# Sharing the evacuation of projected queries between ScalarE and VectorE in the 16-head cross attention

A Trainium2 kernel in raw Bass, reviewed for correctness before it was run.

## The reference

~~~python
import numpy as np
import jax
import jax.numpy as jnp
def _softmax(x, axis=-1):
    return jax.nn.softmax(x, axis=axis)
def _gelu(x):
    return jax.nn.gelu(x, approximate=True)
def _silu(x):
    return jax.nn.silu(x)
def _sigmoid(x):
    return jax.nn.sigmoid(x)
def _layernorm(x, axis=-1, eps=1e-05):
    m = jnp.mean(x, axis=axis, keepdims=True)
    v = jnp.var(x, axis=axis, keepdims=True)
    return (x - m) / jnp.sqrt(v + eps)
def _scatter_add(tgt, idx, src, axis=0):
    return tgt.at[idx].add(src)
def _segment_sum(src, seg, n):
    return jax.ops.segment_sum(src, seg, n)
kernel_name = 'mk_xattn_ffn_d2_seqx_r4_0bff32'
def setup_inputs(seed: int=0):
    np.random.seed(seed)
    _w = jnp.asarray
    def _rec_inputs():
        import jax
        import jax.numpy as jnp
        _rk = jax.random.key(seed)
        x = -0.000125 + 0.9999 * jax.random.normal(jax.random.fold_in(_rk, 1), (8, 512, 256), jnp.float32)
        _lenS = 512 - jax.random.randint(jax.random.fold_in(_rk, 7), (8,), 0, max(1, 512 // 4) + 1, jnp.int32)
        _lenS2 = 1024 - jax.random.randint(jax.random.fold_in(_rk, 8), (8,), 0, max(1, 1024 // 4) + 1, jnp.int32)
        _ctx_2048P = jax.random.normal(jax.random.fold_in(_rk, 11), (8, 16, 512), jnp.float32)
        _ctx_2048c = jax.random.dirichlet(jax.random.fold_in(_rk, 511), 0.3 * jnp.ones((16,), jnp.float32), (8, 1024))
        _ctx_2048t = jnp.einsum('bsk,bkd->bsd', _ctx_2048c, _ctx_2048P)
        _ctx_2048t = _ctx_2048t * jax.lax.rsqrt(jnp.mean(jnp.square(_ctx_2048t)) + 1e-12) * 0.953939
        ctx_2048 = -1.39393e-06 + 0.999914 * (_ctx_2048t + 0.3 * jax.random.normal(jax.random.fold_in(_rk, 611), (8, 1024, 512), jnp.float32))
        _validS = jnp.arange(512)[None, :] < _lenS[:, None]
        _validS2 = jnp.arange(1024)[None, :] < _lenS2[:, None]
        _causal = jnp.tril(jnp.ones((512, 512), dtype=bool))
        mask_BxS2_ik0 = jnp.where(jnp.broadcast_to(_validS2[:, :], (8, 1024)), 0, 1).astype(jnp.int32)
        return (x, ctx_2048, mask_BxS2_ik0)
    x, ctx_2048, mask_BxS2_ik0 = _rec_inputs()
    def _L0_xattn_setup():
        import jax, jax.numpy as jnp
        import numpy as np
        B, N, DIM = (8, 1024, 256)
        M, CTX = (64, 512)
        HEADS, DH = (16, 64)
        INNER = HEADS * DH
        EPS = 1e-06
        def _split_heads(t):
            b, n, _ = t.shape
            return t.reshape(b, n, HEADS, DH).transpose(0, 2, 1, 3)
        key = jax.random.key(seed)
        ks = jax.random.split(key, 6)
        x = jax.random.normal(ks[0], (B, N, DIM), dtype=jnp.float32)
        context = jax.random.normal(ks[1], (B, M, CTX), dtype=jnp.float32)
        Wq = jax.random.normal(ks[2], (DIM, INNER), dtype=jnp.float32) / np.sqrt(DIM)
        Wkv = jax.random.normal(ks[3], (CTX, 2 * INNER), dtype=jnp.float32) / np.sqrt(CTX)
        null_kv = jax.random.normal(ks[4], (2, DH), dtype=jnp.float32) / np.sqrt(2.0)
        Wout = jax.random.normal(ks[5], (INNER, DIM), dtype=jnp.float32) / np.sqrt(INNER)
        ln_scale = jnp.ones((DIM,), dtype=jnp.float32)
        ln_bias = jnp.zeros((DIM,), dtype=jnp.float32)
        return {'x': x, 'context': context, 'Wq': Wq, 'Wkv': Wkv, 'null_kv': null_kv, 'Wout': Wout, 'ln_scale': ln_scale, 'ln_bias': ln_bias}
    _L0_xattn_all = _L0_xattn_setup()
    _L0_xattn_in = {k: v for k, v in _L0_xattn_all.items() if k in ('Wq', 'Wkv', 'null_kv', 'Wout', 'ln_scale', 'ln_bias')}
    del _L0_xattn_all
    def _L0_ffn_setup():
        import jax, jax.numpy as jnp
        import numpy as np
        HIDDEN = 256
        INNER = 1024
        def _weight_quant(w):
            scale = 1.0 / jnp.clip(jnp.mean(jnp.abs(w)), 1e-05)
            wq = jnp.clip(jnp.round(w * scale), -1.0, 1.0) / scale
            return w + jax.lax.stop_gradient(wq - w)
        def _act_quant(x):
            scale = 127.0 / jnp.clip(jnp.max(jnp.abs(x), axis=-1, keepdims=True), 1e-05)
            xq = jnp.clip(jnp.round(x * scale), -128.0, 127.0) / scale
            return x + jax.lax.stop_gradient(xq - x)
        def _bitlinear(x, w):
            return jnp.einsum('bsi,oi->bso', _act_quant(x), _weight_quant(w))
        key = jax.random.key(seed)
        k0, k1, k2, k3 = jax.random.split(key, 4)
        x = jax.random.normal(k0, (4, 512, HIDDEN), dtype=jnp.float32)
        w_gate = jax.random.normal(k1, (INNER, HIDDEN), dtype=jnp.float32) / np.sqrt(HIDDEN)
        w_up = jax.random.normal(k2, (INNER, HIDDEN), dtype=jnp.float32) / np.sqrt(HIDDEN)
        w_down = jax.random.normal(k3, (HIDDEN, INNER), dtype=jnp.float32) / np.sqrt(INNER)
        return {'x': x, 'w_gate': w_gate, 'w_up': w_up, 'w_down': w_down}
    _L0_ffn_all = _L0_ffn_setup()
    _L0_ffn_in = {k: v for k, v in _L0_ffn_all.items() if k in ('w_gate', 'w_up', 'w_down')}
    del _L0_ffn_all
    def _L1_xattn_setup():
        import jax, jax.numpy as jnp
        import numpy as np
        UNITS = 256
        NUM_HEADS = 8
        def _split_heads(x, n):
            B, S, D = x.shape
            return x.reshape(B, S, n, D // n).transpose(0, 2, 1, 3)
        key = jax.random.key(seed)
        k1, k2, k3 = jax.random.split(key, 3)
        B, S = (8, 256)
        memory = jax.random.normal(k1, (B, S, 2 * UNITS), dtype=jnp.float32)
        query = jax.random.normal(k2, (B, S, UNITS), dtype=jnp.float32)
        seq_mask = jax.random.randint(k3, (B, S), 0, 2, dtype=jnp.int32)
        b = jnp.zeros((1,), dtype=jnp.float32)
        return {'memory': memory, 'query': query, 'seq_mask': seq_mask, 'b': b}
    _L1_xattn_all = _L1_xattn_setup()
    _L1_xattn_in = {k: v for k, v in _L1_xattn_all.items() if k in ('b',)}
    del _L1_xattn_all
    def _L1_ffn_setup():
        import jax, jax.numpy as jnp
        import numpy as np
        N_EMBD = 256
        N_STATE = 1024
        key = jax.random.key(seed)
        k_x, k_w1, k_b1, k_w2, k_b2 = jax.random.split(key, 5)
        x = jax.random.normal(k_x, (4, 512, N_EMBD), dtype=jnp.float32)
        w1 = jax.random.normal(k_w1, (N_EMBD, N_STATE), dtype=jnp.float32) * (1.0 / np.sqrt(N_EMBD))
        b1 = jax.random.normal(k_b1, (N_STATE,), dtype=jnp.float32) * 0.02
        w2 = jax.random.normal(k_w2, (N_STATE, N_EMBD), dtype=jnp.float32) * (1.0 / np.sqrt(N_STATE))
        b2 = jax.random.normal(k_b2, (N_EMBD,), dtype=jnp.float32) * 0.02
        return {'x': x, 'w1': w1, 'b1': b1, 'w2': w2, 'b2': b2}
    _L1_ffn_all = _L1_ffn_setup()
    _L1_ffn_in = {k: v for k, v in _L1_ffn_all.items() if k in ('w1', 'b1', 'w2', 'b2')}
    del _L1_ffn_all
    return {'x': x, 'ctx_2048': ctx_2048, 'mask_BxS2_ik0': mask_BxS2_ik0, 'L0_xattn_Wq': _L0_xattn_in['Wq'], 'L0_xattn_Wkv': _L0_xattn_in['Wkv'], 'L0_xattn_null_kv': _L0_xattn_in['null_kv'], 'L0_xattn_Wout': _L0_xattn_in['Wout'], 'L0_xattn_ln_scale': _L0_xattn_in['ln_scale'], 'L0_xattn_ln_bias': _L0_xattn_in['ln_bias'], 'L0_ffn_w_gate': _L0_ffn_in['w_gate'], 'L0_ffn_w_up': _L0_ffn_in['w_up'], 'L0_ffn_w_down': _L0_ffn_in['w_down'], 'L1_xattn_b': _L1_xattn_in['b'], 'L1_ffn_w1': _L1_ffn_in['w1'], 'L1_ffn_b1': _L1_ffn_in['b1'], 'L1_ffn_w2': _L1_ffn_in['w2'], 'L1_ffn_b2': _L1_ffn_in['b2']}
def reference(x, ctx_2048, mask_BxS2_ik0, L0_xattn_Wq, L0_xattn_Wkv, L0_xattn_null_kv, L0_xattn_Wout, L0_xattn_ln_scale, L0_xattn_ln_bias, L0_ffn_w_gate, L0_ffn_w_up, L0_ffn_w_down, L1_xattn_b, L1_ffn_w1, L1_ffn_b1, L1_ffn_w2, L1_ffn_b2):
    import jax
    import jax.numpy as jnp
    def _L0_xattn_ref(x, context, Wq, Wkv, null_kv, Wout, ln_scale, ln_bias):
        import jax, jax.numpy as jnp
        import numpy as np
        B, N, DIM = (8, 1024, 256)
        M, CTX = (64, 512)
        HEADS, DH = (16, 64)
        INNER = HEADS * DH
        EPS = 1e-06
        def _split_heads(t):
            b, n, _ = t.shape
            return t.reshape(b, n, HEADS, DH).transpose(0, 2, 1, 3)
        scale = DH ** (-0.5)
        b = x.shape[0]
        q = _split_heads(jnp.einsum('bnd,df->bnf', x, Wq))
        kv = jnp.einsum('bmc,cf->bmf', context, Wkv)
        k, v = jnp.split(kv, 2, axis=-1)
        k, v = (_split_heads(k), _split_heads(v))
        nk = jnp.broadcast_to(null_kv[0], (b, HEADS, 1, DH))
        nv = jnp.broadcast_to(null_kv[1], (b, HEADS, 1, DH))
        k = jnp.concatenate((nk, k), axis=-2)
        v = jnp.concatenate((nv, v), axis=-2)
        q = q * scale
        sim = jnp.einsum('bhid,bhjd->bhij', q, k)
        attn = jax.nn.softmax(sim, axis=-1)
        out = jnp.einsum('bhij,bhjd->bhid', attn, v)
        out = out.transpose(0, 2, 1, 3).reshape(b, -1, INNER)
        out = jnp.einsum('bnf,fd->bnd', out, Wout)
        mu = jnp.mean(out, axis=-1, keepdims=True)
        var = jnp.var(out, axis=-1, keepdims=True)
        out = (out - mu) * jax.lax.rsqrt(var + EPS) * ln_scale + ln_bias
        return out
    def _L0_ffn_ref(x, w_gate, w_up, w_down):
        import jax, jax.numpy as jnp
        import numpy as np
        HIDDEN = 256
        INNER = 1024
        def _weight_quant(w):
            scale = 1.0 / jnp.clip(jnp.mean(jnp.abs(w)), 1e-05)
            wq = jnp.clip(jnp.round(w * scale), -1.0, 1.0) / scale
            return w + jax.lax.stop_gradient(wq - w)
        def _act_quant(x):
            scale = 127.0 / jnp.clip(jnp.max(jnp.abs(x), axis=-1, keepdims=True), 1e-05)
            xq = jnp.clip(jnp.round(x * scale), -128.0, 127.0) / scale
            return x + jax.lax.stop_gradient(xq - x)
        def _bitlinear(x, w):
            return jnp.einsum('bsi,oi->bso', _act_quant(x), _weight_quant(w))
        gate = jax.nn.silu(_bitlinear(x, w_gate))
        up = _bitlinear(x, w_up)
        return _bitlinear(gate * up, w_down)
    def _L1_xattn_ref(memory, query, seq_mask, b):
        import jax, jax.numpy as jnp
        import numpy as np
        UNITS = 256
        NUM_HEADS = 8
        def _split_heads(x, n):
            B, S, D = x.shape
            return x.reshape(B, S, n, D // n).transpose(0, 2, 1, 3)
        H = NUM_HEADS
        depth = UNITS // H
        Q = _split_heads(query, H) * depth ** (-0.5)
        k_mem, v_mem = jnp.split(memory, 2, axis=2)
        K = _split_heads(k_mem, H)
        V = _split_heads(v_mem, H)
        logits = jnp.einsum('bhqd,bhkd->bhqk', Q, K) + b[0]
        mask = seq_mask.astype(jnp.float32)[:, None, None, :]
        logits = logits + -1e+30 * (1.0 - mask)
        weights = jax.nn.softmax(logits, axis=-1)
        out = jnp.einsum('bhqk,bhkd->bhqd', weights, V)
        B, _, S, _ = out.shape
        return out.transpose(0, 2, 1, 3).reshape(B, S, UNITS)
    def _L1_ffn_ref(x, w1, b1, w2, b2):
        import jax, jax.numpy as jnp
        import numpy as np
        N_EMBD = 256
        N_STATE = 1024
        h = jax.nn.gelu(jnp.einsum('bse,eh->bsh', x, w1) + b1, approximate=False)
        return jnp.einsum('bsh,he->bse', h, w2) + b2
    x = x + _L0_xattn_ref(_layernorm(x, axis=-1), ctx_2048, L0_xattn_Wq, L0_xattn_Wkv, L0_xattn_null_kv, L0_xattn_Wout, L0_xattn_ln_scale, L0_xattn_ln_bias)
    x = x + _L0_ffn_ref(_layernorm(x, axis=-1), L0_ffn_w_gate, L0_ffn_w_up, L0_ffn_w_down)
    x = x + _L1_xattn_ref(ctx_2048, _layernorm(x, axis=-1), mask_BxS2_ik0, L1_xattn_b)
    x = x + _L1_ffn_ref(_layernorm(x, axis=-1), L1_ffn_w1, L1_ffn_b1, L1_ffn_w2, L1_ffn_b2)
    return x
_drawn_inputs = setup_inputs
def setup_inputs(seed=0):
    import zlib
    import numpy as np
    out = dict(_drawn_inputs(seed))
    spreads = {'L0_xattn_ln_scale': (1.0, 0.2), 'L0_xattn_ln_bias': (0.0, 0.1)}
    factors = {'L0_xattn_null_kv': 8.0, 'L1_ffn_b1': 7.191, 'L1_ffn_b2': 4.909}
    for name, (base, spread) in spreads.items():
        noise = np.random.default_rng([zlib.crc32(name.encode()), seed]).standard_normal(out[name].shape)
        drawn = base * np.exp(spread * noise) if base else spread * noise
        out[name] = jnp.asarray(drawn.astype(out[name].dtype))
    for name, factor in factors.items():
        out[name] = (out[name] * factor).astype(out[name].dtype)
    return out
~~~

## The kernel before

This version passed the check below.

Parts that the change does not touch are left out, as marked.

~~~python
from contextlib import ExitStack
import numpy as np
import concourse.bass as bass
from concourse import mybir
from concourse.alu_op_type import AluOpType as ALU
F32 = mybir.dt.float32
F32R = mybir.dt.float32r
BF16 = mybir.dt.bfloat16
I32 = mybir.dt.int32
ACT = mybir.ActivationFunctionType
AX_X = mybir.AxisListType.X
P = 128
D = 256
DC = D // P
S = 512
QT = S // P
M = 1024
MT = M // P
C = 512
CC = C // P
SLOT = 1024
HALF = S // 2
# ... lines 23 to 29 left out
def cross_attention_16(nc, batches, x, ctx, Wq, Wkv, null_kv, Wout, ln_scale, ln_bias, x1):
    HEADS, DH = 16, 64
    INNER = HEADS * DH
    PAIRS = HEADS // 2
    QUADS = PAIRS // 2
    STEPS = 8
    SCALE = DH ** -0.5
    EVEN = ["S2", "K0'", "S3", "K1'", "S4", "Q'", "S5", "V0", "S6", "V1", "S7", "S0'", "S1'"]
    ODD = ["S2", "K0'", "S3", "K1'", "S4", "Q'", "S5", "S6", "S7", "S0'", "S1'"]
    LAST = ["S2", "C0", "S3", "C1", "S4", "C2", "S5", "C3", "S6", "X", "S7", "K0'", "K1'", "Q'", "OUT", "S0'", "S1'"]
    FINAL = [n for n in LAST if n[0] == "S" and n[-1] != "'"] + ["OUT"]
    TURNED = ["C0", "C1", "C2", "C3", "X"]
    HEAD = ["C0", "C1", "C2", "C3", "X", "K0'", "K1'", "Q'", "S0'", "S1'"]
    BANK0 = PAIRS * (STEPS + 2) + 1
    PER_QUAD = len(EVEN) + len(ODD)
    PER_BATCH = (QUADS - 1) * PER_QUAD + len(EVEN) + len(LAST)
    assert PER_QUAD % 2 == 0 and PER_BATCH % 2 == 0
    class At:
# ... lines 48 to 73 left out
        def step(self, s):
            return self.b * (PAIRS * STEPS) + self.q * (2 * STEPS) + (self.odd * STEPS + s)
        def half(self, h):
            return self.b * (PAIRS * 2) + self.q * 4 + (2 * self.odd + h)
        def bank0(self, s):
# ... lines 79 to 81 left out
    def odd_offset(odd):
        return len(EVEN) if odd else 0
    def head_slot(name):
        n = HEAD.index(name)
        return n % 2, n // 2
# ... lines 87 to 100 left out
    with ExitStack() as es:
        def sb(name, shape, dt=F32):
            return es.enter_context(nc.sbuf_tensor("a_" + name, shape, dt))
        def sem(name):
            return es.enter_context(nc.semaphore("a_" + name))
# ... lines 106 to 133 left out
        rmat = sb("rmat", [P, 2, 2, 4, DH])
        p = [sb(f"probs{i}", [P, M]) for i in range(2)]
        pt = [sb(f"pt{i}", [P, 2, MT, HALF]) for i in range(2)]
        rb, tmp = sb("rb", [P, 2, HALF]), sb("tmp", [P, HALF])
        oT = sb("oT", [P, PAIRS, S])
        turned_raw = [q_raw[:, :, :].rearrange("p e m -> p (e m)"), k_raw[:, :]]
        wq_all, wq_null = [t[:, :, :, :].rearrange("p e k q -> p (e k q)")[:, 0:DC * INNER].rearrange(
            "p (c n) -> p c n", c=DC) for t in pt]
        yn, xo = xn, sb("xo", [P, QT, D])
        slot = [es.enter_context(nc.psum_tensor(f"a_slot{i}", [P, SLOT], F32)) for i in range(2)]
        tb = [es.enter_context(nc.psum_tensor(f"a_tb{i}", [P, 512], F32)) for i in range(2)]
        pv = [es.enter_context(nc.psum_tensor(f"a_pv{i}", [P, 512], F32)) for i in range(2)]
        const_loaded, ident_done, null_done = sem("const_loaded"), sem("ident_done"), sem("null_done")
        null_ready = sem("null_ready")
        x_loaded, ctx_loaded = sem("x_loaded"), [sem(f"ctx_loaded{i}") for i in range(2)]
        wk_loaded, wq_loaded, wv_loaded = sem("wk_loaded"), sem("wq_loaded"), sem("wv_loaded")
        wk_split, wq_split, wv_split = sem("wk_split"), sem("wq_split"), sem("wv_split")
        slot_full, slot_free = [sem(f"slot_full{i}") for i in range(2)], [sem(f"slot_free{i}") for i in range(2)]
        tb_full, tb_free = [sem(f"tb_full{i}") for i in range(2)], [sem(f"tb_free{i}") for i in range(2)]
        hi_done, lo_done = sem("hi_done"), sem("lo_done")
        xn_done, ln_chain, rstd_done = sem("xn_done"), [sem(f"ln_chain{i}") for i in "xy"], [sem(f"rstd_done{i}") for i in "xy"]
        r_loaded = sem("r_loaded")
        k_hi, k_lo, q_split = sem("k_hi"), sem("k_lo"), sem("q_split")
        max_done, bias_done = sem("max_done"), sem("bias_done")
        null_scored = sem("null_scored")
        z_done, p0_done, den_done, r_done = sem("z_done"), sem("p0_done"), sem("den_done"), sem("r_done")
        pv_done, tmp_done, norm_done = sem("pv_done"), sem("tmp_done"), sem("norm_done")
        yn_done, y_chain, x1_ready, x1_stored = sem("yn_done"), sem("y_chain"), sem("x1_ready"), sem("x1_stored")
        wk_dram = Wkv[:, 0:INNER].rearrange("(c p) n -> p c n", p=P)
        wv_dram = Wkv[:, INNER:2 * INNER].rearrange("(c p) n -> p c n", p=P)
        wq_dram = Wq.rearrange("(c p) n -> p c n", p=P)
        x_dram = x.rearrange("b (t p) d -> b p t d", p=P)
        x1_dram = x1.rearrange("b (t p) d -> b p t d", p=P)
        ctx_dram = ctx.rearrange("b (g t p) c -> b g p t c", p=P, t=2)
        block = es.enter_context(nc.Block())
        @block.sync
        def _(sp):
            def load_context(b, g):
                if not (isinstance(b, int) and b == 0 and g < 2):
                    sp.wait_ge(hi_done, b * 5 + (g - 2 if g < 2 else g - 1))
                sp.dma_start(ctx_in[g % 2][:, :, :], ctx_dram[bass.ds(b, 1), g].rearrange(
                    "o p t c -> (o p) t c")).then_inc(ctx_loaded[g % 2], 16)
            def load_x(dst, b, done):
                sp.dma_start(dst[:, :, :], x_dram[bass.ds(b, 1)].rearrange("o p t d -> (o p) t d")).then_inc(done, 16)
            def load_kq(pair, col):
                sp.wait_ge(wk_split, pair * 2)
                sp.dma_start(wk_raw[:, :, :], wk_dram[:, :, bass.ds(col, P)]).then_inc(wk_loaded, 16)
                sp.wait_ge(wq_split, pair * 2)
                sp.dma_start(wq_raw[:, :, :], wq_dram[:, :, bass.ds(col, P)]).then_inc(wq_loaded, 16)
# ... lines 183 to 197 left out
            for dst, src in ((wout[:, :, :], Wout.rearrange("(j p) d -> p j d", p=P)),
# ... lines 199 to 203 left out
                             (null_v[DH:P, :], null_kv[1].rearrange("(d o) -> d o", o=1))):
                sp.dma_start(dst, src).then_inc(const_loaded, 16)
            load_v(0, 0)
            load_kq(1, P)
# ... lines 208 to 228 left out
        def _(pool):
# ... lines 230 to 248 left out
            def split_kq(pair, par, k_slot, q_slot):
                pool.wait_ge(slot_free[k_slot[0]], k_slot[1] + 1)
                alone(pool)
                for e in range(2):
                    nc.gpsimd.tensor_scalar(kst[par][e][:, :], k_raw[:, :], 1.0, 0.0, ALU.mult, ALU.add
                                            ).then_inc(k_hi, 1)
                pool.wait_ge(slot_free[q_slot[0]], q_slot[1] + 1)
                alone(pool)
                split(q_raw[:, :, :], [t[:, :, :] for t in qs[par]], q_split, pair * 2)
            def write_hi(where, b, g):
                pool.wait_ge(slot_free[where[0]], where[1] + 1)
                alone(pool)
                dst = cT[0][:, :, g * 256:(g + 1) * 256] if g < 4 else xT[0][:, :, :]
# ... lines 262 to 306 left out
        def _(pe):
            def acquire(where):
                i, n = where
                pe.wait_ge(slot_free[i], n)
                return slot[i]
            def three(out, a, b, start, stop):
# ... lines 313 to 322 left out
            def x_slot(where, b):
# ... lines 324 to 328 left out
                mm.then_inc(slot_full[where[0]], 1)
            def keys(where, pair, n, turned=None):
                if n == 0:
                    pe.wait_ge(wk_split, pair * 2 + 2)
                    if turned is not None:
                        pe.wait_ge(lo_done, turned * 5 + 4)
                out = acquire(where)[:, 0:512]
                for c in range(CC):
                    mm = three(out, [w[:, c, :] for w in wk], [t[:, c, n * 512:(n + 1) * 512] for t in cT],
                               c == 0, c == CC - 1)
                mm.then_inc(slot_full[where[0]], 1)
            def queries(where, pair, turned=None):
                if turned is not None:
                    pe.wait_ge(lo_done, turned * 5 + 5)
                pe.wait_ge(wq_split, pair * 2 + 2)
                out = acquire(where)[:, 0:S]
# ... lines 345 to 364 left out
            def scores(where, pair, par, s):
                t, e = s // 2, s % 2
                if s == 0:
                    pe.wait_ge(k_lo, pair * 2 + 2)
                    pe.wait_ge(q_split, pair * 2 + 2)
                out = acquire(where)
                for n in range(2):
# ... lines 372 to 375 left out
            def transposes(at, s):
                i, n = at.score_slot(s)
                pe.wait_ge(slot_free[i], n + 1)
                for k in range(2):
                    pe.wait_ge(tb_free[k], at.bank0(s) if k == 0 else at.step(s))
                    for j in range(4):
                        m = (4 * k + j) * P
                        mm = nc.tensor.transpose(tb[k][:, j * P:(j + 1) * P], p[s % 2][:, m:m + P], ident[:, :])
                    mm.then_inc(tb_full[k], 1)
            def weighted_values(at, h, quarter):
                if quarter == 0:
                    pe.wait_ge(tb_free[0], at.bank0(4 * h + 3) + 1)
                    pe.wait_ge(tb_free[1], at.step(4 * h + 3) + 1)
                    pe.wait_ge(norm_done, at.half(0))
                if h == 0 and quarter in (0, 2):
                    i, n = at.even().slot(f"V{quarter // 2}")
                    pe.wait_ge(slot_free[i], n + 1)
                for k in range(2 * quarter, 2 * quarter + 2):
                    for e in range(2):
# ... lines 395 to 399 left out
            def spread_norms(at, h):
                pe.wait_ge(r_done, at.half(h) * 3 + 3)
                pe.wait_ge(tb_free[0], at.bank0_norm(h))
                out = tb[0][:, :].rearrange("p (w q) -> p w q", w=2)
# ... lines 404 to 408 left out
            def output(at):
                where = at.slot("OUT")
                out = acquire(where)
                pe.wait_ge(norm_done, at.half(2))
                for t in range(QT):
                    for j in range(PAIRS):
# ... lines 415 to 468 left out
        def _(act):
            def filled(where):
                i, n = where
                act.wait_ge(slot_full[i], n + 1)
                return slot[i]
            def copy_turned(where, b, g, pair):
                src = filled(where)
                if g == 0:
                    act.wait_ge(q_split, pair * 2)
                elif g == 1:
                    act.wait_ge(k_lo, pair * 2)
                    act.wait_ge(k_hi, pair * 2)
                else:
                    act.wait_ge(lo_done, b * 5 + (g - 1))
                nc.scalar.copy(turned_raw[g % 2], src[:, :]).then_inc(slot_free[where[0]], 1)
            def copy_k(where, pair, n, turned=None):
                src = filled(where)
                if n == 0 and turned is not None:
                    act.wait_ge(lo_done, turned * 5 + 4)
                elif n == 0:
                    act.wait_ge(k_lo, pair * 2)
                    act.wait_ge(k_hi, pair * 2)
                nc.scalar.copy(k_raw[:, n * 512:(n + 1) * 512], src[:, 0:512]).then_inc(slot_free[where[0]], 1)
            def copy_q(where, pair, turned=None):
                src = filled(where)
                if turned is not None:
                    act.wait_ge(lo_done, turned * 5 + 5)
                else:
                    act.wait_ge(q_split, pair * 2)
                for e in range(2):
                    for half in range(2):
                        ins = nc.scalar.copy(q_raw[half * DH:(half + 1) * DH, e, :], src[e * DH:(e + 1) * DH, 0:S])
                ins.then_inc(slot_free[where[0]], 1)
            def exponent(where, step, s):
                act.wait_ge(bias_done, step + 1)
                if not (isinstance(step, int) and step <= 1):
                    act.wait_ge(tb_full[1], step - 1)
                src = filled(where)
                nc.scalar.activation(p[s % 2][:, :], src[:, :], ACT.Exp, bias=bias[:, s:s + 1], scale=SCALE,
                                     accum_out=dsum[:, s:s + 1]).then_inc(slot_free[where[0]], 1)
            def store_turned(at, s):
                act.wait_ge(tb_full[0], at.bank0(s) + 1)
                h, t, e = s // 4, (s // 2) % 2, s % 2
                nc.scalar.copy(pt[h][:, e, 0:4, t * P:(t + 1) * P],
                               tb[0][:, :].rearrange("p (k q) -> p k q", k=4)).then_inc(tb_free[0], 1)
            def null_exponent(at, h):
                act.wait_ge(z_done, at.half(h) + 1)
                nc.scalar.activation(p0[:, 4 * h:4 * h + 4], zb[:, 4 * h:4 * h + 4], ACT.Exp).then_inc(p0_done, 1)
            def copy_norm(at, h):
                act.wait_ge(tb_full[0], at.bank0_norm(h) + 1)
                act.wait_ge(norm_done, at.half(h))
                nc.scalar.copy(rb[:, :, :], tb[0][:, :].rearrange("p (w q) -> p w q", w=2)).then_inc(tb_free[0], 1)
            for g in range(5):
                copy_turned(head_slot(TURNED[g]), 0, g, 0)
            for n in range(2):
                copy_k(head_slot(f"K{n}'"), 0, n, 0)
            copy_q(head_slot("Q'"), 0, 0)
            for s in range(2):
                exponent(head_slot(f"S{s}'"), s, s)
            def body(at):
                nxt = at.pair(1)
                for s in range(STEPS):
# ... lines 531 to 545 left out
                    if s in (3, 4) and not at.odd:
                        where = at.slot(f"V{s - 3}")
                        nc.scalar.copy(v[:, 4 * (s - 3):4 * (s - 2), :],
                                       filled(where)[:, :].rearrange("p (t n) -> p t n", t=4)
                                       ).then_inc(slot_free[where[0]], 1)
                    if s == 4:
                        null_exponent(at, 0)
# ... lines 553 to 556 left out
                if at.last:
                    where = at.slot("OUT")
                    nc.scalar.copy(yn[:, :, :], filled(where)[:, :].rearrange("p (t d) -> p t d", t=QT)
                                   ).then_inc(slot_free[where[0]], 1)
                    if at.more:
                        for s in range(2):
                            exponent(at.slot(f"S{s}'"), at.step(8 + s), s)
            all_pairs(act, body)
        @block.vector
        def _(dve):
            def filled(where):
                i, n = where
                dve.wait_ge(slot_full[i], n + 1)
                return slot[i]
            def maximum(where, step, s, par):
                src = filled(where)
                nc.vector.tensor_reduce(negmax[:, s:s + 1], src[:, :], AX_X, ALU.max, negate=True
                                        ).then_inc(max_done, 1)
                dve.wait_ge(max_done, step + 1)
                nc.vector.tensor_scalar(bias[:, s:s + 1], negmax[:, s:s + 1], SCALE, neg_null[par][:, s:s + 1],
                                        ALU.mult, ALU.min).then_inc(bias_done, 1)
            def store_turned(at, s):
                dve.wait_ge(tb_full[1], at.step(s) + 1)
                h, t, e = s // 4, (s // 2) % 2, s % 2
                nc.vector.tensor_copy(pt[h][:, e, 4:8, t * P:(t + 1) * P],
                                      tb[1][:, :].rearrange("p (k q) -> p k q", k=4)).then_inc(tb_free[1], 1)
            def key_lo(pair, par, e):
                dve.wait_ge(k_hi, pair * 2 + e + 1)
                own, other = slice(e * DH, (e + 1) * DH), slice((1 - e) * DH, (2 - e) * DH)
                nc.vector.tensor_tensor(kst[par][e][other, :], k_raw[own, :], kst[par][e][own, :].bitcast(F32),
                                        ALU.subtract).then_inc(k_lo, 1)
            def null_scores(b):
                fills = b * BANK0
                dve.wait_ge(tb_full[0], fills + 1)
                nc.vector.tensor_scalar(null_all[:, :, :], tb[0][:, 0:QT * HEADS].rearrange("p (t h) -> p t h", t=QT),
                                        -SCALE, None, ALU.mult).then_inc(tb_free[0], 1)
                dve.wait_ge(tb_free[0], fills + 1)
            def null_of_pair(pair_in_batch, pair, par):
                nc.vector.tensor_copy(neg_null[par][:, :].rearrange("p (t e) -> p t e", e=2),
                                      null_all[:, :, bass.ds(pair_in_batch * 2, 2)]).then_inc(null_ready, 1)
                dve.wait_ge(null_ready, pair + 1)
            def null_shift(at, h):
                c = slice(4 * h, 4 * h + 4)
                dve.wait_ge(bias_done, at.step(4 * h + 3) + 1)
                nc.vector.tensor_tensor(zb[:, c], bias[:, c], neg_null[at.par][:, c], ALU.subtract).then_inc(z_done, 1)
            def denominators(at, h):
                c = slice(4 * h, 4 * h + 4)
                n = at.half(h)
                dve.wait_ge(p0_done, n + 1)
                i, k = at.score_slot(4 * h + 3)
                dve.wait_ge(slot_free[i], k + 1)
                nc.vector.tensor_tensor(den[:, c], dsum[:, c], p0[:, c], ALU.add).then_inc(den_done, 1)
                dve.wait_ge(den_done, n + 1)
                nc.vector.reciprocal(rden[:, c], den[:, c]).then_inc(r_done, 1)
            def repeat_norms(at, h):
                c = slice(4 * h, 4 * h + 4)
                dve.wait_ge(r_done, at.half(h) * 3 + 1)
                r64 = rden[:, c].unsqueeze(2).to_broadcast([P, 4, DH])
                nc.vector.tensor_copy(rmat[:, h, 0, :, :], r64).then_inc(r_done, 1)
# ... lines 616 to 641 left out
            def normalise_x(b):
# ... lines 643 to 645 left out
                for t in range(QT):
                    ins = nc.vector.tensor_scalar(xn[:, t, :], x_in[:, t, :], mv[0][:, t, 0:1], rstd[0][:, t, :],
                                                  ALU.subtract, ALU.mult)
                ins.then_inc(xn_done, 1)
            def write_lo(b, g):
                parts = [t[:, :, g * 256:(g + 1) * 256] for t in cT] if g < 4 else [t[:, :, :] for t in xT]
                src = turned_raw[g % 2].rearrange("p (c m) -> p c m", c=CC if g < 4 else DC)
                dve.wait_ge(hi_done, b * 5 + (g + 1))
                nc.vector.tensor_tensor(parts[1], src, parts[0].bitcast(F32), ALU.subtract).then_inc(lo_done, 1)
            def y_statistics(b, where):
                dve.wait_ge(slot_free[where[0]], where[1] + 1)
                statistics(1, [yn[:, t, :] for t in range(QT)], 1e-6, b)
            def normalise_y(b):
                dve.wait_ge(rstd_done[1], b * 2 + 2)
                for t in range(QT):
                    ins = nc.vector.tensor_scalar(yn[:, t, :], yn[:, t, :], mv[1][:, t, 0:1], rstd[1][:, t, :],
                                                  ALU.subtract, ALU.mult)
                ins.then_inc(yn_done, 1)
            x_statistics(0)
            normalise_x(0)
            for g in range(5):
                write_lo(0, g)
            dve.wait_ge(const_loaded, 7 * 16)
            nc.vector.tensor_tensor(wq_null.rearrange("p c (h d) -> p (c h) d", h=HEADS),
                                    wq_all.rearrange("p c (h d) -> p (c h) d", h=HEADS),
                                    null_k[:, :].unsqueeze(1).to_broadcast([P, DC * HEADS, DH]), ALU.mult
                                    ).then_inc(null_done, 1)
            dve.wait_ge(null_done, 1)
            nc.vector.tensor_reduce(wn_raw[:, :, :].rearrange("p c h -> p (c h)"),
                                    wq_null.rearrange("p c (h d) -> p (c h) d", h=HEADS), AX_X, ALU.add
                                    ).then_inc(null_done, 1)
            dve.wait_ge(null_done, 2)
            nc.vector.tensor_copy(wn[0][:, :, :], wn_raw[:, :, :]).then_inc(null_done, 1)
            dve.wait_ge(null_done, 3)
            nc.vector.tensor_tensor(wn[1][:, :, :], wn_raw[:, :, :], wn[0][:, :, :].bitcast(F32), ALU.subtract
                                    ).then_inc(null_done, 1)
            for e in range(2):
                key_lo(0, 0, e)
            null_scores(0)
            null_of_pair(0, 0, 0)
            for s in range(2):
                maximum(head_slot(f"S{s}'"), s, s, 0)
            def body(at):
                nxt = at.pair(1)
                for s in range(STEPS):
                    if s < 6:
                        maximum(at.slot(f"S{s + 2}"), at.step(s + 2), s + 2, at.par)
                    elif not at.last:
                        maximum(at.slot(f"S{s - 6}'"), at.step(s + 2), s - 6, 1 - at.par)
                    if at.last and at.more and 1 <= s < 6:
                        write_lo(at.b + 1, s - 1)
                    store_turned(at, s)
                    if at.after_batch:
                        if s == 3:
                            y_statistics(at.b - 1, at.before("OUT"))
                        if s == 7:
                            normalise_y(at.b - 1)
                    if at.last_quad and not at.odd and not at.final:
                        if s == 3:
                            x_statistics(at.b + 1)
                        if s == 5:
                            normalise_x(at.b + 1)
                    if s in (3, 4) and not at.last:
                        key_lo(nxt, 1 - at.par, s - 3)
                    if s == 3:
                        null_shift(at, 0)
                        if not at.last:
                            null_of_pair(at.q * 2 + (at.odd + 1), nxt, 1 - at.par)
                    if s == 5:
                        denominators(at, 0)
                    if s == 6:
                        repeat_norms(at, 0)
                        null_shift(at, 1)
                    if s == 7:
                        denominators(at, 1)
                        repeat_norms(at, 1)
                for h in range(2):
# ... lines 723 to 734 left out
def ternary_ffn(nc, batches, x1, w_gate, w_up, w_down, x2):
    F = 1024
    FC = F // P
    ROUND = 1.5 * 2.0 ** 23
    TAIL = 3
# ... lines 740 to 753 left out
    with ExitStack() as es:
        def sb(name, shape, dt=F32):
            return es.enter_context(nc.sbuf_tensor("b_" + name, shape, dt))
        def sem(name):
            return es.enter_context(nc.semaphore("b_" + name))
# ... lines 759 to 776 left out
        gate = es.enter_context(nc.psum_tensor("b_gate", [P, F], F32))
        up = es.enter_context(nc.psum_tensor("b_up", [P, F], F32))
        hT = es.enter_context(nc.psum_tensor("b_hT", [P, F], BF16))
        xT = es.enter_context(nc.psum_tensor("b_xT", [P, F], BF16))
        down = [es.enter_context(nc.psum_tensor(f"b_down{i}", [P, 512], F32)) for i in range(2)]
# ... lines 782 to 793 left out
        BLOCKS = [(FC, DC), (FC, DC), (DC, FC)]
        block = es.enter_context(nc.Block())
        @block.sync
        def _(sp):
# ... lines 798 to 810 left out
            def body(k, i, first, last):
# ... lines 812 to 815 left out
                if not (isinstance(k, int) and k == 0 and i == 0):
                    store(b - 1, 1 - i)
                    if not last:
                        sp.wait_ge(x_stored[1 - i], k * 16 + 16 if i else k * 16)
                        load(xo[1 - i], b + 1, r_loaded[1 - i])
            all_batches(sp, body)
# ... lines 822 to 825 left out
        def _(pool):
            identity(nc, pool, ident, const_done)
            nc.gpsimd.memset(ones[:, :], 1.0).then_inc(const_done, 1)
            nc.gpsimd.memset(half[:, :, :], -0.5).then_inc(const_done, 1)
            pool.wait_ge(const_done, 4)
            nc.gpsimd.tensor_copy(identb[:, :], ident[:, :]).then_inc(const_done, 1)
            def root(b):
                pool.wait_ge(stats_done, b + 1)
                nc.gpsimd.tensor_tensor(rstd[:, :, 0:1], mv[:, :, 1:2], half[:, :, :], ALU.pow).then_inc(rstd_done, 1)
            def scale(b):
                pool.wait_ge(xs_done, b + 1)
                alone(pool)
                for t in range(QT):
                    ins = nc.gpsimd.tensor_scalar(xr[:, t, :], xn[:, t, :], xs[:, t:t + 1], ROUND, ALU.mult, ALU.add)
                ins.then_inc(xscaled, 1)
            root(0)
            scale(0)
# ... lines 843 to 914 left out
        def _(act):
            for i, (rows, cols) in enumerate(BLOCKS):
                for part in range(2):
                    act.wait_ge(wT_full, 2 * i + part + 1)
                    nc.scalar.copy(wT[i][:, part * F:(part + 1) * F], hT[:, :]).then_inc(wT_done, 1)
            def copy_x(b):
                act.wait_ge(xT_full, b + 1)
                nc.scalar.copy(xqT[:, :, :].rearrange("p t d -> p (t d)"), xT[:, :]).then_inc(xqT_done, 1)
            def unshift(tile, par):
                act.wait_ge(clipped, tile + 1)
                nc.scalar.activation(hq[par][:, :], hs[par][:, :], ACT.Copy, bias=-ROUND).then_inc(hq_done, 1)
            def copy_h(tile, par):
                act.wait_ge(hT_full, tile + 1)
                nc.scalar.copy(hqT[par][:, :], hT[:, :]).then_inc(hqT_done, 1)
            copy_x(0)
            def body(k, i, first, last):
# ... lines 931 to 947 left out
        def _(dve):
            LINKS = 2 * QT + 2
            def statistics(b, i, loads):
# ... lines 951 to 958 left out
                dve.wait_ge(chain, base + 2 * QT)
                nc.vector.tensor_scalar(mv[:, :, 1:2], mv[:, :, 1:2], 1e-5, None, ALU.add).then_inc(stats_done, 1)
            def normalise(b, i):
                dve.wait_ge(rstd_done, b + 1)
                wait(dve, xscaled, b)
                for t in range(QT):
                    ins = nc.vector.tensor_scalar(xn[:, t, :], x_in[i][:, t, :], mv[:, t, 0:1], rstd[:, t, :],
                                                  ALU.subtract, ALU.mult)
                ins.then_inc(xn_done, 1)
            def x_scales(b, i):
                base = b * LINKS + 2 * QT
# ... lines 970 to 975 left out
                nc.vector.reciprocal(xs[:, :], xstep[:, :]).then_inc(xs_done, 1)
                nc.vector.tensor_scalar(uscale[i][:, :], xstep[:, :], wmean[:, 1:2], None, ALU.mult).then_inc(gu_scale, 1)
                nc.vector.tensor_scalar(gscale[i][:, :], xstep[:, :], wmean[:, 0:1], None, ALU.mult).then_inc(gu_scale, 1)
            def round_x(b):
                dve.wait_ge(xscaled, b + 1)
# ... lines 981 to 983 left out
                dve.wait_ge(xclipped, b + 1)
                nc.vector.tensor_scalar(xq[:, :, :], xr[:, :, :], -ROUND, None, ALU.add).then_inc(xq_done, 1)
            def product(tile, i, n):
                par, c = n % 2, slice(n, n + 1)
# ... lines 988 to 1000 left out
                nc.vector.tensor_scalar(hs[par][:, :], h[par][:, :], hscale[:, c], ROUND, ALU.mult, ALU.add
                                        ).then_inc(hchain, 1)
                nc.vector.tensor_scalar(dscale[:, c], hstep[:, c], wmean[:, 2:3], None, ALU.mult).then_inc(scaled, 1)
                dve.wait_ge(hchain, tile * 4 + 4)
                nc.vector.tensor_scalar(hs[par][:, :], hs[par][:, :], ROUND + 127.0, ROUND - 128.0, ALU.min, ALU.max
# ... lines 1006 to 1027 left out
            for i in range(3):
# ... lines 1029 to 1032 left out
                dve.wait_ge(wchain, 4 + 2 * i)
                nc.vector.tensor_scalar(wq[i][:, :], w, -ROUND, None, ALU.add).then_inc(wq_done, 1)
            def body(k, i, first, last):
                b = k * 2 + i
# ... lines 1037 to 1055 left out
def cross_attention_8(nc, batches, x2, ctx, mask, b_logit, x3):
    HEADS, DH = 8, 32
    GH = 4
    GROUPS = HEADS // GH
    GD = GH * DH
    STEPS = QT * GH
    US = STEPS // 2
    AHEAD = 2
    OPEN = ["K0'", "K1'", "K2'", "K3'", "Q0'", "Q1'", "S0'", "S1'"]
    EXTRA = {3: "Q0'", 5: "Q1'", 7: "K0'", 9: "K1'", 11: "K2'", 13: "K3'"}
    FILLS = []
# ... lines 1067 to 1069 left out
    FINAL = [f"S{s}" for s in range(AHEAD, STEPS)]
    assert len(OPEN) % 2 == 0 and len(FILLS) % 2 == 0
    BIG = 3e38
# ... lines 1073 to 1120 left out
    with ExitStack() as es:
        def sb(name, shape, dt=F32):
            return es.enter_context(nc.sbuf_tensor("c_" + name, shape, dt))
        def sem(name):
            return es.enter_context(nc.semaphore("c_" + name))
# ... lines 1126 to 1142 left out
        slot = [es.enter_context(nc.psum_tensor(f"c_slot{i}", [P, SLOT], F32)) for i in range(2)]
        tb = [es.enter_context(nc.psum_tensor(f"c_tb{i}", [P, 512], F32)) for i in range(2)]
        pv = [es.enter_context(nc.psum_tensor(f"c_pv{h}", [P, 2, HALF], F32)) for h in range(2)]
# ... lines 1146 to 1162 left out
        def _(sp):
            def of(dram, b, g=None):
                if g is None:
                    return dram[bass.ds(b, 1)].rearrange("o p t c -> (o p) t c")
# ... lines 1167 to 1203 left out
        def _(pool):
            identity(nc, pool, ident, const_done)
            nc.gpsimd.memset(half[:, :, :], -0.5).then_inc(const_done, 1)
            pool.wait_ge(const_done, 3)
            nc.gpsimd.tensor_scalar(identr[:, :], ident[:, :], 1.0, 0.0, ALU.mult, ALU.add).then_inc(const_done, 1)
            def root(b):
                pool.wait_ge(stats_done, b + 1)
                nc.gpsimd.tensor_tensor(rstd[:, :, 0:1], mv[:, :, 1:2], half[:, :, :], ALU.pow).then_inc(rstd_done, 1)
                pool.wait_ge(rstd_done, b * 2 + 1)
                alone(pool)
# ... lines 1214 to 1252 left out
        def _(pe):
            def acquire(where):
                wait(pe, slot_free[where[0]], where[1])
                return slot[where[0]]
            def turn_keys(where, group, e):
# ... lines 1258 to 1263 left out
            def turn_queries(where, group, two):
# ... lines 1265 to 1272 left out
                mm.then_inc(slot_full[where[0]], 1)
            def scores(where, g, s, operand=None):
                if operand:
                    assert operand[0] != where[0]
                    pe.wait_ge(slot_free[operand[0]], operand[1] + 1)
                out = acquire(where)
                t, e = s // GH, s % GH
# ... lines 1280 to 1337 left out
        def _(act):
            def copy_out(where, dst, n):
                act.wait_ge(slot_full[where[0]], where[1] + 1)
                nc.scalar.copy(dst, slot[where[0]][:, 0:n].bitcast(F32R)).then_inc(slot_free[where[0]], 1)
            def exponent(where, index, g, s):
                act.wait_ge(slot_free[where[0]], where[1] + 1)
                wait(act, tb_full[1], index * STEPS + (s - 1))
                if s % US == 0:
# ... lines 1346 to 1354 left out
            def copy_sums(b, g, h, unit):
                act.wait_ge(pv_done, unit + 1)
                wait(act, pv_turned, unit)
                nc.scalar.copy(pvs[:, :], pv[h][:, 0, :]).then_inc(pv_copied, 1)
            def copy_operand(where, name, g):
                n = int(name[1])
# ... lines 1361 to 1383 left out
        def _(dve):
            LINKS = 2 * QT
# ... lines 1386 to 1396 left out
            def normalise_x(b):
                dve.wait_ge(rstd_done, b * 2 + 2)
                wait(dve, qn_done, b * (GROUPS * 2 * QT))
                for t in range(QT):
                    ins = nc.vector.tensor_scalar(xn[:, t, :], x_in[:, t, :], mv[:, t, 0:1], rstd[:, t, :],
                                                  ALU.subtract, ALU.mult)
                ins.then_inc(xn_done, 1)
            def make_penalty(b):
                dve.wait_ge(mask_loaded, b * 16 + 16)
# ... lines 1406 to 1411 left out
            def minimum(where, index, s):
# ... lines 1413 to 1415 left out
                nc.vector.tensor_tensor_reduce(masked[s % 2][:, :], slot[where[0]][:, :], penalty[:, :], 1.0, BIG,
                                               ALU.add, ALU.min, shift[:, s % 4:s % 4 + 1]
                                               ).then_inc(slot_free[where[0]], 1)
            def store_turned(gr, s):
                dve.wait_ge(tb_full[1], gr.step(s) + 1)
# ... lines 1421 to 1468 left out
def gelu_ffn(nc, batches, x3, w1, b1, w2, b2, out):
    F = 1024
    FC = F // P
# ... lines 1472 to 1479 left out
    with ExitStack() as es:
        def sb(name, shape, dt=F32):
            return es.enter_context(nc.sbuf_tensor("d_" + name, shape, dt))
        def sem(name):
            return es.enter_context(nc.semaphore("d_" + name))
# ... lines 1485 to 1495 left out
        x_psum = es.enter_context(nc.psum_tensor("d_px", [P, DC * S], F32))
        h_psum = [es.enter_context(nc.psum_tensor(f"d_ph{i}", [P, S], F32)) for i in range(2)]
        y_psum = [es.enter_context(nc.psum_tensor(f"d_py{i}", [P, S], F32)) for i in range(2)]
# ... lines 1499 to 1669 left out
def two_layers(nc, batches, x, ctx, mask, Wq, Wkv, null_kv, Wout, ln_scale, ln_bias, w_gate, w_up, w_down,
               b_logit, w1, b1, w2, b2, out):
    x1, x2, x3 = (nc.dram_tensor(n, (batches, S, D), F32, kind="Internal").ap() for n in ("x1", "x2", "x3"))
# ... lines 1673 to 1676 left out
_INS = ["x", "ctx_2048", "mask_BxS2_ik0", "L0_xattn_Wq", "L0_xattn_Wkv", "L0_xattn_null_kv", "L0_xattn_Wout",
        "L0_xattn_ln_scale", "L0_xattn_ln_bias", "L0_ffn_w_gate", "L0_ffn_w_up", "L0_ffn_w_down", "L1_xattn_b",
        "L1_ffn_w1", "L1_ffn_b1", "L1_ffn_w2", "L1_ffn_b2"]
def kernel(**inputs):
# ... lines 1681 to 1684 left out
    for name in _INS:
        a = np.ascontiguousarray(inputs[name])
        arrays[f"in_{name}"] = a
        args.append(nc.dram_tensor(f"in_{name}", a.shape, mybir.dt.from_np(a.dtype), kind="ExternalInput").ap())
    shape = inputs["x"].shape
    out = nc.dram_tensor("out", shape, F32, kind="ExternalOutput").ap()
# ... lines 1691 to 1693 left out
~~~

## The change

The projected queries of each head pair leave PSUM through four half-partition copies that ScalarE used to run alone. The change gives the two copies into the upper half of `q_raw` to VectorE and leaves the two into the lower half on ScalarE. A new semaphore, `q_copied`, lets ScalarE's last copy free the PSUM slot on behalf of both engines. ScalarE, which also carries the exponentials, should lose about half of this work on every pair.

~~~diff
--- before.py
+++ after.py
@@ -154,9 +154,9 @@
         xn_done, ln_chain, rstd_done = sem("xn_done"), [sem(f"ln_chain{i}") for i in "xy"], [sem(f"rstd_done{i}") for i in "xy"]
         r_loaded = sem("r_loaded")
         k_hi, k_lo, q_split = sem("k_hi"), sem("k_lo"), sem("q_split")
         max_done, bias_done = sem("max_done"), sem("bias_done")
-        null_scored = sem("null_scored")
+        q_copied = sem("q_copied")
         z_done, p0_done, den_done, r_done = sem("z_done"), sem("p0_done"), sem("den_done"), sem("r_done")
         pv_done, tmp_done, norm_done = sem("pv_done"), sem("tmp_done"), sem("norm_done")
         yn_done, y_chain, x1_ready, x1_stored = sem("yn_done"), sem("y_chain"), sem("x1_ready"), sem("x1_stored")
         wk_dram = Wkv[:, 0:INNER].rearrange("(c p) n -> p c n", p=P)
@@ -494,12 +494,11 @@
                 if turned is not None:
                     act.wait_ge(lo_done, turned * 5 + 5)
                 else:
                     act.wait_ge(q_split, pair * 2)
-                for e in range(2):
-                    for half in range(2):
-                        ins = nc.scalar.copy(q_raw[half * DH:(half + 1) * DH, e, :], src[e * DH:(e + 1) * DH, 0:S])
-                ins.then_inc(slot_free[where[0]], 1)
+                nc.scalar.copy(q_raw[0:DH, 0, :], src[0:DH, 0:S])
+                act.wait_ge(q_copied, pair + 1)
+                nc.scalar.copy(q_raw[0:DH, 1, :], src[DH:P, 0:S]).then_inc(slot_free[where[0]], 1)
             def exponent(where, step, s):
                 act.wait_ge(bias_done, step + 1)
                 if not (isinstance(step, int) and step <= 1):
                     act.wait_ge(tb_full[1], step - 1)
@@ -579,8 +578,16 @@
                 dve.wait_ge(tb_full[1], at.step(s) + 1)
                 h, t, e = s // 4, (s // 2) % 2, s % 2
                 nc.vector.tensor_copy(pt[h][:, e, 4:8, t * P:(t + 1) * P],
                                       tb[1][:, :].rearrange("p (k q) -> p k q", k=4)).then_inc(tb_free[1], 1)
+            def copy_q(where, pair, turned=None):
+                src = filled(where)
+                if turned is not None:
+                    dve.wait_ge(lo_done, turned * 5 + 5)
+                else:
+                    dve.wait_ge(q_split, pair * 2)
+                nc.vector.tensor_copy(q_raw[DH:P, 0, :], src[0:DH, 0:S])
+                nc.vector.tensor_copy(q_raw[DH:P, 1, :], src[DH:P, 0:S]).then_inc(q_copied, 1)
             def key_lo(pair, par, e):
                 dve.wait_ge(k_hi, pair * 2 + e + 1)
                 own, other = slice(e * DH, (e + 1) * DH), slice((1 - e) * DH, (2 - e) * DH)
                 nc.vector.tensor_tensor(kst[par][e][other, :], k_raw[own, :], kst[par][e][own, :].bitcast(F32),
@@ -678,8 +685,9 @@
             nc.vector.tensor_copy(wn[0][:, :, :], wn_raw[:, :, :]).then_inc(null_done, 1)
             dve.wait_ge(null_done, 3)
             nc.vector.tensor_tensor(wn[1][:, :, :], wn_raw[:, :, :], wn[0][:, :, :].bitcast(F32), ALU.subtract
                                     ).then_inc(null_done, 1)
+            copy_q(head_slot("Q'"), 0, 0)
             for e in range(2):
                 key_lo(0, 0, e)
             null_scores(0)
             null_of_pair(0, 0, 0)
@@ -694,8 +702,12 @@
                         maximum(at.slot(f"S{s - 6}'"), at.step(s + 2), s - 6, 1 - at.par)
                     if at.last and at.more and 1 <= s < 6:
                         write_lo(at.b + 1, s - 1)
                     store_turned(at, s)
+                    if s == 2 and not at.last:
+                        copy_q(at.slot("Q'"), nxt)
+                    if s == 7 and at.last and at.more:
+                        copy_q(at.slot("Q'"), nxt, at.b + 1)
                     if at.after_batch:
                         if s == 3:
                             y_statistics(at.b - 1, at.before("OUT"))
                         if s == 7:
~~~

## The check

The check is the build for the chip, then a run in the instruction-level simulator with its race detector on. The run must end, and the outputs must be finite and agree with the reference within bounds. The ways it can end:

A. it passes
B. a data race: two accesses to the same memory (SBUF, PSUM or DRAM) that nothing orders, a PSUM bank conflict among them
C. a semaphore race: a wait that different increments can meet, or an increment or clear that is not ordered with a wait and can change what the wait sees
D. deadlock or hang: instructions wait on each other for ever, whether the build finds the cycle, the simulator stops, or the run times out
E. NaN or inf turns up in an output or on the way
F. wrong values: finite, but they differ from the reference by more than the check allows
G. a read of memory that was never written or still holds another tile's data, or an access out of bounds
H. the build refuses the kernel: no space, an operand or instruction that the hardware rules do not allow, or a check of the builder such as low-precision accumulation
I. the chip stops the program with an error

## The review, before the run

**PSUM slot of `Q'` (least trusted).** `queries` fills `acquire(where)[:, 0:S]`. That is 512 fp32 columns, which is exactly the first 2 KiB bank of a two-bank slot.

Both engines start from the same event. ACT's `filled(where)` and DVE's `filled(where)` each wait for `slot_full[i] >= n + 1`. The remaining waits are also the same on both sides: `q_split >= pair * 2`, or `lo_done >= turned * 5 + 5`.

ACT then issues `nc.scalar.copy(q_raw[0:DH, 0, :], src[0:DH, 0:S])`. DVE issues `nc.vector.tensor_copy(q_raw[DH:P, 0, :], src[0:DH, 0:S])`. Both read partitions 0–63 of the same bank, so the same two quadrants.

The only new edge is `act.wait_ge(q_copied, pair + 1)`, and it stands after ACT's first copy. It orders both DVE copies before ACT's second copy. Nothing orders ACT's first copy against either DVE copy. DVE's second copy reads partitions 64–127, which are other quadrants, so the exposed pair is first copy against first copy. It recurs for all 64 pairs, the head included.

The Trainium skill's page "PSUM — Partial Sum Buffer" says two engines on one bank and quadrant at once raise a collision even when both only read, and that the readers can receive wrong data. The visible old code keeps such readers apart. `exponent` waits for `bias_done`, which follows the maximum on the same slot, and `store_turned` gives `tb[0]` to ACT and `tb[1]` to DVE. A detector that counts bank conflicts should report this pair. One that demands a write would not, and that is the main route to a pass.

**`q_raw` writes.** ACT writes partitions 0–63 and DVE 64–127, for both `e`. They are disjoint, and the four destinations match the old loop (`half` 0 and 1, `e` 0 and 1). Values are unchanged.

**`q_raw` reuse.** In the ordinary case `q_split >= pair * 2` means Pool has finished the previous split. In the turned case `lo_done >= turned * 5 + 5` covers group 4, the last one held in `q_raw`. `write_lo` for that group has itself waited for `hi_done`, so Pool's read is covered. Safe.

**Consumer.** Pool's split waits for `slot_free[q_slot[0]]`. That increment sits on ACT's second copy, which follows `q_copied`, which sits on DVE's second copy. Pool reads and PE refills are ordered behind all four copies.

**Counts.** `q_copied` rises once per pair: once in the head for pair 0, then once per body that has a successor. ACT waits for `pair + 1`, so pair 0 needs 1 and pair 63 needs 64. There is one producer and one waiter. `slot_free` still rises once per fill, only from ACT.

**Deadlock, ordinary pair.** DVE waits for `Q'` at `s == 2`, after `maximum` of S4 and `store_turned(2)`. `Q'` follows S4 and precedes S5 in `EVEN` and `ODD`. `exponent` of S4 already requires `tb_full[1] >= step - 1`, so transposes of step 2 are done by then. No cycle appears.

**Deadlock, last pair.** The copy comes at `s == 7`, before `denominators(at, 1)`. A cycle needs PE to run `spread_norms(at, 1)` before filling `Q'`. The list has `Q'` before `OUT`, but the PE body is not shown, so a small doubt stays. In the head, `copy_q` follows all five `write_lo` calls, so `lo_done` can reach 5.

**Operands.** A start-partition shift from 0 to 64 was already used by ACT copies and by `key_lo`. Each DVE copy has one PSUM input and writes SBUF. `null_scored` has no visible use, so replacing it is fine.

The unordered ACT and DVE reads of one PSUM bank decide the forecast.

Chances: A 33%, B 55%, C 2%, D 6%, E 0.5%, F 1%, G 0.5%, H 1.5%, I 0.5%.

Forecast: B.

## The result

The version failed with a data race.

~~~text
PsumBankConflict: PSUM bank conflict (core 0): DVE READ(a_slot1) and the earlier Activation READ(a_slot1) both use PSUM bank 2, partitions 0-31, and nothing orders them: the earlier instruction is Activation instruction #8 and engine DVE is only synchronized with Activation instructions through #6. Two engines may not access one 2048-byte PSUM bank within the same 32-partition quadrant at the same time, reads included and whether or not their bytes overlap (here partitions 0-63 on Activation and 0-63 on DVE): the bank is one single-ported RAM per partition and the hardware does not arbitrate. On trn2 the NEFF runs to completion and NRT reports TRAINIUM_NC_ERROR_TYPE_PSUM_COLLISION (NRT_EXEC_COMPLETED_WITH_ERR, code 1004), a colliding read can return corrupted data and a colliding Activation or DVE write is mostly dropped; measured for every pairing of a PE write, an Activation read or write and a DVE read or write in one block, clean across quadrants and across banks. Order the two with a semaphore wait, or put them on different banks. (neuron-cc's scheduler fences such pairs, in a pass concourse does not run; Tile serializes the accesses to each PSUM bank.)
Prior Instruction I-7112 : ACT TensorCopy wait:S[a_lo_done]>=5 out=[dt.float32@a_q_raw_set:[[1024, 64], [1, 512]]] in=[dt.float32@a_slot1_set:[[1024, 64], [1, 512]]] 
Current Instruction I-9148 : DVE TensorCopy wait:S[a_lo_done]>=5 out=[dt.float32@a_q_raw_set+65536:[[1024, 64], [1, 512]]] in=[dt.float32@a_slot1_set:[[1024, 64], [1, 512]]] 
~~~

## The repair

A later version passed the same check. Against the failing version:

~~~diff
--- before.py
+++ after.py
@@ -491,19 +491,19 @@
                 nc.scalar.copy(k_raw[:, n * 512:(n + 1) * 512], src[:, 0:512]).then_inc(slot_free[where[0]], 1)
             def copy_q(where, pair, turned=None):
                 src = filled(where)
                 if turned is not None:
                     act.wait_ge(lo_done, turned * 5 + 5)
                 else:
                     act.wait_ge(q_split, pair * 2)
                 nc.scalar.copy(q_raw[0:DH, 0, :], src[0:DH, 0:S])
                 act.wait_ge(q_copied, pair + 1)
-                nc.scalar.copy(q_raw[0:DH, 1, :], src[DH:P, 0:S]).then_inc(slot_free[where[0]], 1)
+                nc.scalar.copy(q_raw[DH:P, 0, :], src[0:DH, 0:S]).then_inc(slot_free[where[0]], 1)
             def exponent(where, step, s):
                 act.wait_ge(bias_done, step + 1)
                 if not (isinstance(step, int) and step <= 1):
                     act.wait_ge(tb_full[1], step - 1)
                 src = filled(where)
                 nc.scalar.activation(p[s % 2][:, :], src[:, :], ACT.Exp, bias=bias[:, s:s + 1], scale=SCALE,
                                      accum_out=dsum[:, s:s + 1]).then_inc(slot_free[where[0]], 1)
             def store_turned(at, s):
                 act.wait_ge(tb_full[0], at.bank0(s) + 1)
@@ -579,19 +579,19 @@
                 h, t, e = s // 4, (s // 2) % 2, s % 2
                 nc.vector.tensor_copy(pt[h][:, e, 4:8, t * P:(t + 1) * P],
                                       tb[1][:, :].rearrange("p (k q) -> p k q", k=4)).then_inc(tb_free[1], 1)
             def copy_q(where, pair, turned=None):
                 src = filled(where)
                 if turned is not None:
                     dve.wait_ge(lo_done, turned * 5 + 5)
                 else:
                     dve.wait_ge(q_split, pair * 2)
-                nc.vector.tensor_copy(q_raw[DH:P, 0, :], src[0:DH, 0:S])
+                nc.vector.tensor_copy(q_raw[0:DH, 1, :], src[DH:P, 0:S])
                 nc.vector.tensor_copy(q_raw[DH:P, 1, :], src[DH:P, 0:S]).then_inc(q_copied, 1)
             def key_lo(pair, par, e):
                 dve.wait_ge(k_hi, pair * 2 + e + 1)
                 own, other = slice(e * DH, (e + 1) * DH), slice((1 - e) * DH, (2 - e) * DH)
                 nc.vector.tensor_tensor(kst[par][e][other, :], k_raw[own, :], kst[par][e][own, :].bitcast(F32),
                                         ALU.subtract).then_inc(k_lo, 1)
             def null_scores(b):
                 fills = b * BANK0
                 dve.wait_ge(tb_full[0], fills + 1)
~~~

## Which parts matter

Each of these was run through the same check:

- only the part of the repair at lines 500 to 500 (from `nc.scalar.copy(q_raw[0:DH, 1, :], src[DH:P, 0:S]).then_inc(slot_free[w`) of the failing version: failed with a data race, as before
- only the part of the repair at lines 588 to 588 (from `nc.vector.tensor_copy(q_raw[DH:P, 0, :], src[0:DH, 0:S])`) of the failing version: passed the check

## Why

**The fault.** The change splits the evacuation of one PSUM slot between two engines and orders them only at the end. ACT issues `nc.scalar.copy(q_raw[0:DH, 0, :], src[0:DH, 0:S])`. DVE issues `nc.vector.tensor_copy(q_raw[DH:P, 0, :], src[0:DH, 0:S])`. Both read partitions 0–63 of the first 512 fp32 columns of the slot, which are one 2 KiB bank.

The destinations are disjoint, but the source bank and its two lower quadrants are shared. `act.wait_ge(q_copied, pair + 1)` comes after ACT's first copy, so it orders both DVE copies before ACT's second copy and what follows it, not against ACT's first. No wait places ACT's first copy before or after DVE's first.

**How the message arises.** In the head, `Q'` has index 7 in `HEAD`, so `head_slot` gives slot 1, fill 3. Each slot is two banks, so `a_slot1` starting at bank 2 agrees with the message. Both engines wait for `slot_full[1] >= 4` and for `lo_done >= 0 * 5 + 5`, the wait printed on both instructions.

ACT's instructions are five `copy_turned`, two `copy_k`, then the first copy of `copy_q`. Counted from one, that is #8. PE may fill `Q'` after `slot_free[1] >= 3`: fills 0 to 2 of slot 1 are C1, C3 and K0', and K0' is freed by ACT's #6. Through PE, DVE therefore knows ACT up to #6 and no further, as the message says.

**The repair.** Line 588 removes the fault. DVE's first copy becomes `nc.vector.tensor_copy(q_raw[0:DH, 1, :], src[DH:P, 0:S])`, so both DVE copies read partitions 64–127 while ACT's first copy reads 0–63. The quadrants differ, so no order is needed there. ACT's second copy stays behind `q_copied` whichever half it reads. The part runs agree: line 588 alone passed, and line 500 alone failed with a data race as before, since both first copies still read `src[0:DH]`. This cures the conflict and does not merely hide it.

**Line 500.** It has nothing to do with the race, but it is not optional. With line 588 alone, ACT's second copy and DVE's first both write `q_raw[0:DH, 1, :]`, and `copy_q` no longer writes `q_raw[DH:P, 0, :]`. Line 500 gives that block back to ACT.

The partial version passed even so. `turned_raw[0]` is a view of `q_raw`, and `copy_turned` for g = 4 writes through it in every batch, so the block would hold old finite data, not unwritten memory. `key_lo` with e = 0 puts the low part of the keys in rows 64–127 of `kst[par][0]`. If the scores contract that tile with the split of `q_raw[:, 0, :]`, the stale queries multiply only small correction terms.

The score matmuls are left out above, so this account of the pass is an inference, and the size of the error was not measured. The pass does not show the partial version to be right.

**Not settled.** The report names only the pair in the head. Inside `copy_q` the two first copies have no order for later pairs either, but ACT's calls in the body are left out above, so whether a surrounding wait orders them there cannot be checked, and no separate report shows it.

## On a chip

Yes, if the two reads overlap in time. The Trainium skill's page "PSUM — Partial Sum Buffer" reports that a ScalarE read with a VectorE read on one bank and quadrant raises `PSUM_COLLISION`, that the run completes with status 1004, and that colliding readers mostly get wrong data. That page and the tool message are the basis; this kernel was not run on a chip.

## The review in hindsight

The review was right and named the exact pair that the tool reported. The deciding step was to compare the source ranges as well as the destinations: both first copies read `src[0:DH, 0:S]`, and the new wait on `q_copied` "stands after ACT's first copy". It also saw that DVE's second copy, on partitions 64–127, was outside the conflict, which is what the repair uses.

It gave 33% to a pass mainly because a detector might demand a write. The message says "reads included", so that doubt is closed for this checker. The remark that the conflict recurs for all 64 pairs was not confirmed: the run reports it only for the head, and ACT's calls in the body are not shown.

The small deadlock doubt about the last pair is answered by the repaired version, which keeps every `copy_q` call in the same place and passed.

## What to carry to other kernels

When the emptying of a PSUM tile is split between ScalarE and VectorE, list the source bank and the 32-partition quadrants of every instruction on both sides. Disjoint destinations do not help, and two reads conflict like a read and a write. Divide the work by source quadrant or by bank, or make one engine wait, before its first access that shares one, until the other engine's accesses to it are complete; a join at the end orders only what follows it. After moving copies between engines, also tick off every destination block, because a version that left one block unwritten still passed this check.
